# Reworked tensor-engine waits that guard the two shared side PSUM banks around the projection, the sum transposes and the end of each batch

A Trainium2 kernel in raw Bass, reviewed for correctness before it was run.

## The reference

~~~python
import numpy as np
import jax
import jax.numpy as jnp
def _softmax(x, axis=-1):
    return jax.nn.softmax(x, axis=axis)
def _gelu(x):
    return jax.nn.gelu(x, approximate=True)
def _silu(x):
    return jax.nn.silu(x)
def _sigmoid(x):
    return jax.nn.sigmoid(x)
def _layernorm(x, axis=-1, eps=1e-5):
    m = jnp.mean(x, axis=axis, keepdims=True)
    v = jnp.var(x, axis=axis, keepdims=True)
    return (x - m) / jnp.sqrt(v + eps)
def _scatter_add(tgt, idx, src, axis=0):
    return tgt.at[idx].add(src)
def _segment_sum(src, seg, n):
    return jax.ops.segment_sum(src, seg, n)
kernel_name = 'mk_conv_seq_d1_conv_nchw512_4b6f95'
def setup_inputs(seed: int = 0):
    np.random.seed(seed)
    _w = jnp.asarray
    def _rec_inputs():
        import jax
        import jax.numpy as jnp
        _gk = jax.random.key(seed)
        x = -0.0003929 + 0.9999 * jax.random.normal(jax.random.fold_in(_gk, 1), (8, 512, 64, 64), jnp.float32)
        return x
    x = _rec_inputs()
    def _L0_conv_setup():
        import jax, jax.numpy as jnp
        import numpy as np
        LATENT_CH = 64
        def conv1x1(x, w):
            gain = 1.0 / np.sqrt(w.shape[1])
            return jnp.einsum('bchw,oc->bohw', x, w * gain)
        def casual_attention(q, k, v):
            score = jnp.einsum('bcn,bcm->bnm', q, k)
            score = jax.nn.softmax(score, axis=-1)
            return jnp.einsum('bnm,bcm->bnc', score, v)
        key = jax.random.key(seed)
        ks = jax.random.split(key, 8)
        B, C, H, W = (8, 512, 64, 64)
        L, P = (LATENT_CH, 256)
        return {'feature_map': jax.random.normal(ks[0], (B, C, H, W), jnp.float32), 'concepts': jax.random.normal(ks[1], (P, L), jnp.float32), 'w_theta': jax.random.normal(ks[2], (L, C), jnp.float32), 'w_phi': jax.random.normal(ks[3], (L, C), jnp.float32), 'w_g': jax.random.normal(ks[4], (L, C), jnp.float32), 'w_o': jax.random.normal(ks[5], (C, L), jnp.float32), 'gamma_sa': jnp.float32(0.1), 'gamma_moca': jnp.float32(0.1)}
    _L0_conv_all = _L0_conv_setup()
    _L0_conv_in = {k: v for k, v in _L0_conv_all.items() if k in ('concepts', 'w_theta', 'w_phi', 'w_g', 'w_o', 'gamma_sa', 'gamma_moca', )}
    del _L0_conv_all
    return {
        "x": x,
        "L0_conv_concepts": _L0_conv_in["concepts"],
        "L0_conv_w_theta": _L0_conv_in["w_theta"],
        "L0_conv_w_phi": _L0_conv_in["w_phi"],
        "L0_conv_w_g": _L0_conv_in["w_g"],
        "L0_conv_w_o": _L0_conv_in["w_o"],
        "L0_conv_gamma_sa": _L0_conv_in["gamma_sa"],
        "L0_conv_gamma_moca": _L0_conv_in["gamma_moca"],
    }
def reference(x, L0_conv_concepts, L0_conv_w_theta, L0_conv_w_phi, L0_conv_w_g, L0_conv_w_o, L0_conv_gamma_sa, L0_conv_gamma_moca):
    import jax
    import jax.numpy as jnp
    def _L0_conv_ref(feature_map, concepts, w_theta, w_phi, w_g, w_o, gamma_sa, gamma_moca):
        import jax, jax.numpy as jnp
        import numpy as np
        LATENT_CH = 64
        def conv1x1(x, w):
            gain = 1.0 / np.sqrt(w.shape[1])
            return jnp.einsum('bchw,oc->bohw', x, w * gain)
        def casual_attention(q, k, v):
            score = jnp.einsum('bcn,bcm->bnm', q, k)
            score = jax.nn.softmax(score, axis=-1)
            return jnp.einsum('bnm,bcm->bnc', score, v)
        B, C, H, W = feature_map.shape
        L = LATENT_CH
        HW = H * W
        th = conv1x1(feature_map, w_theta).reshape(B, L, HW)
        ph = conv1x1(feature_map, w_phi).reshape(B, L, HW)
        g = conv1x1(feature_map, w_g).reshape(B, L, HW)
        lat = casual_attention(th, ph, g).reshape(B, L, H, W)
        sa_out = gamma_sa * conv1x1(lat, w_o) + feature_map
        enc = conv1x1(sa_out, w_theta).reshape(B, L, HW)
        phi_c = concepts.T[None]
        phi_c = jnp.broadcast_to(phi_c, (B, L, concepts.shape[0]))
        lat2 = casual_attention(enc, phi_c, phi_c).reshape(B, L, H, W)
        out = gamma_moca * conv1x1(lat2, w_o) + sa_out
        return out
    def _gn(v, G=32, eps=1e-5):
        B_, C_, H_, W_ = v.shape
        g = v.reshape(B_, G, C_ // G, H_, W_)
        m = jnp.mean(g, axis=(2, 3, 4), keepdims=True)
        s = jnp.var(g, axis=(2, 3, 4), keepdims=True)
        return ((g - m) / jnp.sqrt(s + eps)).reshape(v.shape)
    def _ln_c(v, eps=1e-6):
        m = jnp.mean(v, axis=1, keepdims=True)
        s = jnp.var(v, axis=1, keepdims=True)
        return (v - m) / jnp.sqrt(s + eps)
    def _ln_t(v, eps=1e-5):
        m = jnp.mean(v, axis=-1, keepdims=True)
        s = jnp.var(v, axis=-1, keepdims=True)
        return (v - m) / jnp.sqrt(s + eps)
    def _to_tokens(v):
        B_, C_, H_, W_ = v.shape
        return v.reshape(B_, C_, H_ * W_).transpose(0, 2, 1)
    def _from_tokens(t, like):
        B_, C_, H_, W_ = like.shape
        return t.transpose(0, 2, 1).reshape(B_, C_, H_, W_)
    x = _L0_conv_ref(x, L0_conv_concepts, L0_conv_w_theta, L0_conv_w_phi, L0_conv_w_g, L0_conv_w_o, L0_conv_gamma_sa, L0_conv_gamma_moca)
    return x
_drawn_inputs = setup_inputs
def setup_inputs(seed=0):
    import zlib
    import numpy as np
    out = dict(_drawn_inputs(seed))
    spreads = {}
    factors = {}
    for name, (base, spread) in spreads.items():
        noise = np.random.default_rng([zlib.crc32(name.encode()), seed]).standard_normal(out[name].shape)
        drawn = base * np.exp(spread * noise) if base else spread * noise
        out[name] = jnp.asarray(drawn.astype(out[name].dtype))
    for name, factor in factors.items():
        out[name] = (out[name] * factor).astype(out[name].dtype)
    return out
~~~

## The kernel before

This version failed with a data race:

~~~text
PsumBankConflict: PSUM bank conflict (core 0): PE WRITE(side_bank1) and the earlier DVE READ(side_bank1) both use PSUM bank 7, partitions 0-31, and nothing orders them: the earlier instruction is DVE instruction #328 and engine PE is only synchronized with DVE instructions through #326. Two engines may not access one 2048-byte PSUM bank within the same 32-partition quadrant at the same time, reads included and whether or not their bytes overlap (here partitions 0-127 on DVE and 0-127 on PE): the bank is one single-ported RAM per partition and the hardware does not arbitrate. On trn2 the NEFF runs to completion and NRT reports TRAINIUM_NC_ERROR_TYPE_PSUM_COLLISION (NRT_EXEC_COMPLETED_WITH_ERR, code 1004), a colliding read can return corrupted data and a colliding Activation or DVE write is mostly dropped; measured for every pairing of a PE write, an Activation read or write and a DVE read or write in one block, clean across quadrants and across banks. Order the two with a semaphore wait, or put them on different banks. (neuron-cc's scheduler fences such pairs, in a pass concourse does not run; Tile serializes the accesses to each PSUM bank.)
Prior Instruction I-4595 : DVE TensorTensor wait:S[lat_stored]>=96 out=[dt.float32@lat_out_set:[[256, 128], [1, 256]]] in=[dt.float32@side_bank1_set:[[512, 128], [65, 4], [1, 64]], dt.float32@inv_set:[[4, 128], [1, 4], [0, 64]]] op=AluOpType.mult  update:S[lat_ready]++1
[cut]
~~~

~~~python
import math
import concourse.bass as bass
from concourse import mybir
from contextlib import ExitStack
BATCH, CH, LATENT, CONCEPTS = 8, 512, 64, 256
PIXELS = 64 * 64
PART = 128
BLOCK = 512
BLOCKS = PIXELS // BLOCK
SUBS = BLOCK // PART
KTILES = CH // PART
KEYTILES = PIXELS // PART
CTILES = CONCEPTS // PART
XSLOTS = 4
NE = 4
MAXES = BLOCKS * SUBS
ENTRIES = MAXES + 1
SHIFT_STEP = 27
SETUP_STEPS = 6
SEARCHED = [min(MAXES, -(-(t + 1) * MAXES // 25)) for t in range(KEYTILES)]
def attention_kernel(nc, x, w_thetaphi, w_g, w_o_t, w_o, concepts_t, concepts, gamma_sa, gamma_moca, consts, out):
    fp32 = mybir.dt.float32
    fp32r = mybir.dt.float32r
    ALU = mybir.AluOpType
    ACT = mybir.ActivationFunctionType
    AX = mybir.AxisListType
    ds = bass.ds
    x_view = x.rearrange("b (k p) n -> b p k n", p=PART)
    out_view = out.rearrange("b (k p) n -> b p k n", p=PART)
    lat_dram = nc.dram_tensor("lat_scratch", (BATCH, PIXELS * LATENT), fp32).ap()
    clat_dram = nc.dram_tensor("clat_scratch", (BATCH, PIXELS * LATENT), fp32).ap()
    lat_store = lat_dram.rearrange("b (j s p c) -> b j p s c", j=BLOCKS, s=SUBS, p=PART)
    clat_store = clat_dram.rearrange("b (j s p c) -> b j p s c", j=BLOCKS, s=SUBS, p=PART)
    lat_load = lat_dram.rearrange("b (l n) -> b l n", l=LATENT)
    clat_load = clat_dram.rearrange("b (l n) -> b l n", l=LATENT)
    ctx = ExitStack()
    with ctx:
        def sb(name, shape, dt=fp32):
            return ctx.enter_context(nc.sbuf_tensor(name, shape, dt))
        def bank(name, shape=(PART, 512)):
            return ctx.enter_context(nc.psum_tensor(name, list(shape), fp32))
        def sem(name):
            return ctx.enter_context(nc.semaphore(name))
        ident = sb("ident", [PART, PART])
        neg_ident = sb("neg_ident", [PART, PART], fp32r)
        two_ident = sb("two_ident", [PART, LATENT], fp32r)
        raw_tp = sb("raw_tp", [PART, KTILES, PART])
        raw_g = sb("raw_g", [PART, KTILES, LATENT])
        raw_o = sb("raw_o", [PART, KTILES, LATENT])
        raw_ot = sb("raw_ot", [PART, CH])
        raw_ct = sb("raw_ct", [PART, CONCEPTS])
        gamma = sb("gamma", [PART, 2])
        w_tp = sb("w_tp", [PART, KTILES, PART])
        w_gs = sb("w_gs", [PART, KTILES, LATENT])
        w_os = sb("w_os", [PART, KTILES, LATENT])
        w_ot_high = sb("w_ot_high", [PART, CH], fp32r)
        w_ot_low = sb("w_ot_low", [PART, CH], fp32r)
        w_to_sum = sb("w_to_sum", [LATENT, LATENT])
        w_to_high = sb("w_to_high", [PART, LATENT], fp32r)
        w_to_low = sb("w_to_low", [PART, LATENT], fp32r)
        ckeys_high = sb("ckeys_high", [PART, CONCEPTS], fp32r)
        ckeys_low = sb("ckeys_low", [PART, CONCEPTS], fp32r)
        cvalues = sb("cvalues", [PART, CTILES, LATENT + 1])
        x_in = sb("x_in", [PART, XSLOTS, KTILES, BLOCK])
        queries = sb("queries", [PART, 2, PIXELS], fp32r)
        queries_shift = sb("queries_shift", [PART, PIXELS], fp32r)
        keys_high = sb("keys_high", [PART, PIXELS], fp32r)
        keys_low = sb("keys_low", [PART, PIXELS], fp32r)
        values = sb("values", [PART, KEYTILES, LATENT + 1])
        search_q = sb("search_q", [PART, 2, BLOCK], fp32r)
        tile_max = sb("tile_max", [PART, SUBS, BLOCKS])
        row_max = sb("row_max", [PART, SUBS], fp32r)
        probs = sb("probs", [PART, NE, BLOCK])
        sums_t = sb("sums_t", [LATENT + 1, BLOCK])
        inv = sb("inv", [PART, SUBS])
        lat_out = sb("lat_out", [PART, SUBS, LATENT])
        lat_in = sb("lat_in", [PART, BLOCK])
        lat_split = sb("lat_split", [PART, BLOCK], fp32r)
        cqueries = sb("cqueries", [PART, BLOCK], fp32r)
        cqueries_shift = sb("cqueries_shift", [PART, BLOCK], fp32r)
        crow_max = sb("crow_max", [PART, SUBS], fp32r)
        cprobs = sb("cprobs", [PART, CTILES, BLOCK])
        csums_t = sb("csums_t", [LATENT + 1, BLOCK])
        cinv = sb("cinv", [PART, SUBS])
        clat_out = sb("clat_out", [PART, SUBS, LATENT])
        mix_in = sb("mix_in", [PART, 2, BLOCK])
        mix = sb("mix", [PART, BLOCK])
        mix_split = sb("mix_split", [PART, BLOCK], fp32r)
        resid = sb("resid", [PART, KTILES, BLOCK])
        score_bank = [bank(f"score_bank{i}") for i in range(2)]
        max_bank = [bank(f"max_bank{i}") for i in range(2)]
        sum_bank = [bank(f"sum_bank{i}") for i in range(2)]
        side_bank = [bank(f"side_bank{i}") for i in range(2)]
        consts_in, weights_in = sem("consts_in"), sem("weights_in")
        x_loaded = [sem(f"x_loaded{i}") for i in range(XSLOTS)]
        search_q_loaded = [sem(f"search_q_loaded{i}") for i in range(2)]
        lat_stored, clat_stored, out_stored = sem("lat_stored"), sem("clat_stored"), sem("out_stored")
        lat_loaded, mix_loaded, resid_loaded = sem("lat_loaded"), sem("mix_loaded"), sem("resid_loaded")
        setup_dve, setup_pe, setup_ready = sem("setup_dve"), sem("setup_pe"), sem("setup_ready")
        thetaphi_ready, values_ready = sem("thetaphi_ready"), sem("values_ready")
        high_ready, low_ready, values_copied = sem("high_ready"), sem("low_ready"), sem("values_copied")
        max_ready, max_taken = sem("max_ready"), sem("max_taken")
        row_max_ready = sem("row_max_ready")
        scores_ready, probs_ready, probs_used = sem("scores_ready"), sem("probs_ready"), sem("probs_used")
        sums_copied, sums_turned = sem("sums_copied"), sem("sums_turned")
        inv_ready, lat_ready = sem("inv_ready"), sem("lat_ready")
        lat_high, lat_low = sem("lat_high"), sem("lat_low")
        enc_ready, enc_high, enc_low = sem("enc_ready"), sem("enc_high"), sem("enc_low")
        cmax_ready, crow_max_ready = sem("cmax_ready"), sem("crow_max_ready")
        cshift_ready, cshift_taken = sem("cshift_ready"), sem("cshift_taken")
        cscores_ready, cprobs_ready = sem("cscores_ready"), sem("cprobs_ready")
        csums_ready, csums_copied, csums_turned = sem("csums_ready"), sem("csums_copied"), sem("csums_turned")
        cinv_ready, clat_ready = sem("cinv_ready"), sem("clat_ready")
        mix_added, mix_high, mix_low = sem("mix_added"), sem("mix_high"), sem("mix_low")
        resid_ready, resid_added = sem("resid_ready"), sem("resid_added")
        raw = lambda ap: ap.bitcast(fp32)
        def block_cols(j):
            return ds(j * BLOCK, BLOCK) if not isinstance(j, int) else slice(j * BLOCK, (j + 1) * BLOCK)
        def q_cols(b, j):
            at = (b % 2) * PIXELS + j * BLOCK
            return ds(at, BLOCK) if not isinstance(at, int) else slice(at, at + BLOCK)
        queries_flat = queries[:, :, :].rearrange("p a n -> p (a n)")
        def schedule(loop, project, attend, finish, tail):
            def batch(b, side):
                project(b)
                attend(b, 0, 0, side, first=True)
                with loop(0, (BLOCKS - 2) // 2) as pair:
                    attend(b, 2 * pair + 1, 1, side)
                    attend(b, 2 * pair + 2, 0, side)
                attend(b, BLOCKS - 1, 1, side, last=True)
                finish(b)
            batch(0, 0)
            batch(1, 1)
            with loop(2, BATCH - 1) as b:
                batch(b, 2)
            batch(BATCH - 1, 2)
            with loop(0, BLOCKS) as j:
                tail(j, True)
            with loop(0, BLOCKS) as j:
                tail(j, False)
        block = ctx.enter_context(nc.Block())
        @block.sync
        def _(sp):
            sp.dma_start(ident[:, :], consts).then_inc(consts_in, 16)
            for dst, src in ((raw_tp[:, :, :], w_thetaphi), (raw_g[:, :, :], w_g), (raw_o[:, :, :], w_o),
                             (cvalues[:, :, 0:LATENT], concepts),
                             (raw_ot[0:64, :], w_o_t), (raw_ot[64:128, :], w_o_t),
                             (raw_ct[0:64, :], concepts_t), (raw_ct[64:128, :], concepts_t),
                             (gamma[:, 0:1], gamma_sa.partition_broadcast(PART)),
                             (gamma[:, 1:2], gamma_moca.partition_broadcast(PART))):
                sp.dma_start(dst, src).then_inc(weights_in, 16)
            def load_x(b, j, slot):
                src = x_view[ds(b, 1), :, :, block_cols(j)].rearrange("a p k n -> (a p) k n")
                sp.dma_start(x_in[:, slot, :, :], src).then_inc(x_loaded[slot], 16)
            for u in range(XSLOTS):
                load_x(0, u, u)
            def load_search_q(b, j, parity):
                sp.dma_start(raw(search_q[:, parity, :]), raw(queries_flat[:, q_cols(b, j)]))\
                  .then_inc(search_q_loaded[parity], 16)
            def project(b):
                for u in range(XSLOTS):
                    sp.wait_ge(values_ready, b * BLOCKS + u + 1)
                    load_x(b, XSLOTS + u, u)
                    if u < 2:
                        sp.wait_ge(low_ready, b * BLOCKS + u + 1)
                        load_search_q(b, u, u)
            def load_next(b, j):
                sp.wait_ge(max_ready, (b * BLOCKS + j + 1) * ENTRIES)
                load_search_q(b, j + 2, j % 2)
            def counted(value):
                return value if isinstance(value, int) else sp.snap(value)
            def load_side(b, j, side):
                n1 = counted((b - 1) * BLOCKS + j)
                n2 = counted((b - 2) * BLOCKS + j)
                if side >= 1:
                    sp.wait_ge(lat_stored, 16 * BLOCKS * b)
                    sp.wait_ge(lat_low, n1)
                    src = lat_load[ds(b - 1, 1), :, block_cols(j)].rearrange("a l n -> (a l) n")
                    sp.dma_start(lat_in[0:64, :], src).then_inc(lat_loaded, 16)
                    sp.dma_start(lat_in[64:128, :], src).then_inc(lat_loaded, 16)
                if side >= 2:
                    load_output(b - 2, j, n2)
            def load_output(b2, j, n2):
                sp.wait_ge(clat_stored, 16 * BLOCKS * (b2 + 1))
                sp.wait_ge(mix_added, n2)
                for half in (0, 64):
                    for i, view in enumerate((lat_load, clat_load)):
                        src = view[ds(b2, 1), :, block_cols(j)].rearrange("a l n -> (a l) n")
                        sp.dma_start(mix_in[half:half + 64, i, :], src).then_inc(mix_loaded, 16)
                sp.wait_ge(out_stored, 16 * n2)
                src = x_view[ds(b2, 1), :, :, block_cols(j)].rearrange("a p k n -> (a p) k n")
                sp.dma_start(resid[:, :, :], src).then_inc(resid_loaded, 16)
            def store_lat(b, j):
                sp.wait_ge(lat_ready, b * BLOCKS + j + 1)
                dst = lat_store[ds(b, 1), ds(j, 1), :, :, :].rearrange("a j p s c -> (a j p) s c")
                sp.dma_start(dst, lat_out[:, :, :]).then_inc(lat_stored, 16)
            def store_clat(b1, j):
                sp.wait_ge(clat_ready, b1 * BLOCKS + j + 1)
                dst = clat_store[ds(b1, 1), ds(j, 1), :, :, :].rearrange("a j p s c -> (a j p) s c")
                sp.dma_start(dst, clat_out[:, :, :]).then_inc(clat_stored, 16)
            def store_out(b2, j):
                sp.wait_ge(resid_added, KTILES * (b2 * BLOCKS + j + 1))
                dst = out_view[ds(b2, 1), :, :, block_cols(j)].rearrange("a p k n -> (a p) k n")
                sp.dma_start(dst, resid[:, :, :]).then_inc(out_stored, 16)
            def attend(b, j, side):
                load_side(b, j, side)
                if j < BLOCKS - 2:
                    load_next(b, j)
                if j == 0 and not (isinstance(b, int) and b == BATCH - 1):
                    sp.wait_ge(values_ready, (b + 1) * BLOCKS)
                    for u in range(XSLOTS):
                        load_x(b + 1, u, u)
                if j > 0:
                    store_lat(b, j - 1)
                if side >= 1:
                    store_clat(b - 1, j)
                if side >= 2:
                    store_out(b - 2, j)
            def tail(j, concept):
                if concept:
                    load_side(BATCH, j, 2)
                    store_clat(BATCH - 1, j)
                    store_out(BATCH - 2, j)
                else:
                    load_output(BATCH - 1, j, counted((BATCH - 1) * BLOCKS + j))
                    store_out(BATCH - 1, j)
            def batch(b, side):
                project(b)
                for j in range(BLOCKS):
                    attend(b, j, side)
                store_lat(b, BLOCKS - 1)
            batch(0, 0)
            batch(1, 1)
            with sp.Fori(2, BATCH - 1) as b:
                batch(b, 2)
            batch(BATCH - 1, 2)
            with sp.Fori(0, BLOCKS) as j:
                tail(j, True)
            with sp.Fori(0, BLOCKS) as j:
                tail(j, False)
            sp.wait_ge(lat_stored, 16 * BATCH * BLOCKS)
            sp.wait_ge(clat_stored, 16 * BATCH * BLOCKS)
            sp.wait_ge(out_stored, 16 * BATCH * BLOCKS)
        @block.scalar
        def _(act):
            def project(b):
                with act.Fori(0, BLOCKS // 2) as pair:
                    for parity in range(2):
                        j = 2 * pair + parity
                        kb = b * BLOCKS + j
                        tp = score_bank[parity]
                        act.wait_ge(thetaphi_ready, kb + 1)
                        nc.scalar.activation(queries_flat[0:64, q_cols(b, j)], tp[0:64, :], ACT.Copy)
                        nc.scalar.activation(keys_high[0:64, block_cols(j)], tp[64:128, :], ACT.Copy)
                        nc.scalar.activation(keys_high[64:128, block_cols(j)], tp[64:128, :], ACT.Copy)
                        nc.scalar.activation(queries_shift[0:64, block_cols(j)], tp[0:64, :], ACT.Copy)\
                            .then_inc(high_ready, 1)
                        act.wait_ge(values_ready, kb + 1)
                        nc.scalar.activation(values[:, ds(j * SUBS, SUBS), 0:LATENT],
                                             side_bank[parity][:, 0:SUBS * LATENT].rearrange("p (s c) -> p s c", s=SUBS),
                                             ACT.Copy).then_inc(values_copied, 1)
            def copy_sums(b, j, parity):
                kb = b * BLOCKS + j
                act.wait_ge(probs_used, (kb + 1) * KEYTILES)
                act.wait_ge(sums_turned, kb)
                nc.scalar.activation(sums_t[:, :], sum_bank[parity][0:LATENT + 1, :], ACT.Copy)\
                    .then_inc(sums_copied, 1)
            def exp_scores(b, j, t):
                n = (b * BLOCKS + j) * KEYTILES + t
                act.wait_ge(scores_ready, n + 1)
                if not (isinstance(n, int) and n < NE):
                    act.wait_ge(probs_used, n - NE + 1)
                nc.scalar.activation(probs[:, t % NE, :], score_bank[t % 2][:, :], ACT.Exp)\
                    .then_inc(probs_ready, 1)
            def concept_step(step, n1):
                if step == "lat":
                    act.wait_ge(lat_loaded, 32 * (n1 + 1))
                    act.wait_ge(enc_ready, n1)
                    nc.scalar.activation(lat_split[:, :], lat_in[:, :], ACT.Copy).then_inc(lat_high, 1)
                if step == "enc":
                    act.wait_ge(enc_ready, n1 + 1)
                    nc.scalar.activation(cqueries[0:64, :], side_bank[0][0:64, :], ACT.Copy)
                    nc.scalar.activation(cqueries_shift[0:64, :], side_bank[0][0:64, :], ACT.Copy)\
                        .then_inc(enc_high, 1)
                if step == "probs":
                    for t in range(CTILES):
                        act.wait_ge(cscores_ready, CTILES * n1 + t + 1)
                        nc.scalar.activation(cprobs[:, t, :], side_bank[1 - t][:, :], ACT.Exp)\
                            .then_inc(cprobs_ready, 1)
                if step == "sums":
                    act.wait_ge(csums_ready, n1 + 1)
                    nc.scalar.activation(csums_t[:, :], side_bank[1][0:LATENT + 1, :], ACT.Copy)\
                        .then_inc(csums_copied, 1)
            def output_step(n2):
                act.wait_ge(mix_added, n2 + 1)
                nc.scalar.activation(mix_split[:, :], mix[:, :], ACT.Copy).then_inc(mix_high, 1)
            def attend(b, j, parity, side, first=False, last=False):
                n = b * BLOCKS + j
                for t in range(KEYTILES):
                    if t == 1 and not first:
                        copy_sums(b, j - 1, 1 - parity)
                    exp_scores(b, j, t)
                    if side >= 1 and t in ACT_CONCEPT:
                        concept_step(ACT_CONCEPT[t], n - BLOCKS)
                    if side >= 2 and t == ACT_OUTPUT:
                        output_step(n - 2 * BLOCKS)
            def tail(j, concept):
                if concept:
                    for step in ("lat", "enc", "probs", "sums"):
                        concept_step(step, (BATCH - 1) * BLOCKS + j)
                    output_step((BATCH - 2) * BLOCKS + j)
                else:
                    output_step((BATCH - 1) * BLOCKS + j)
            schedule(act.Fori, project, attend, lambda b: copy_sums(b, BLOCKS - 1, 1), tail)
        @block.vector
        def _(dve):
            steps = [0]
            def then(ins):
                steps[0] += 1
                ins.then_inc(setup_dve, 1)
                dve.wait_ge(setup_dve, steps[0])
            gain = float(1.0 / math.sqrt(CH))
            out_gain = float(1.0 / math.sqrt(LATENT))
            nc.vector.memset(raw(keys_low[64:128, :]), 0.0)
            nc.vector.memset(raw(queries_shift[64:128, :]), 0.0)
            nc.vector.memset(raw(ckeys_low[64:128, :]), 0.0)
            nc.vector.memset(raw(cqueries_shift[64:128, :]), 0.0)
            nc.vector.memset(values[:, :, LATENT:LATENT + 1], 1.0)
            then(nc.vector.memset(cvalues[:, :, LATENT:LATENT + 1], 1.0))
            nc.vector.memset(raw(keys_low[64:65, :]), 1.0)
            then(nc.vector.memset(raw(ckeys_low[64:65, :]), 1.0))
            dve.wait_ge(consts_in, 16)
            nc.vector.tensor_scalar(neg_ident[:, :], ident[:, :], -1.0, None, ALU.mult)
            nc.vector.tensor_copy(two_ident[0:64, :], ident[0:64, 0:64])
            nc.vector.tensor_copy(two_ident[64:128, :], ident[64:128, 64:128])
            dve.wait_ge(weights_in, 16 * 10)
            nc.vector.tensor_scalar(w_tp[:, :, :], raw_tp[:, :, :], gain, None, ALU.mult)
            then(nc.vector.tensor_scalar(raw_g[:, :, :], raw_g[:, :, :], gain, None, ALU.mult))
            nc.vector.tensor_scalar(w_gs[:, :, :], raw_g[:, :, :], gamma[:, 0:1], None, ALU.mult)
            nc.vector.tensor_scalar(w_os[:, :, :], raw_o[:, :, :], out_gain, None, ALU.mult)
            nc.vector.tensor_scalar(raw_ot[:, :], raw_ot[:, :], out_gain, None, ALU.mult)
            nc.vector.tensor_scalar(cvalues[:, :, 0:LATENT], cvalues[:, :, 0:LATENT], gamma[:, 1:2], None, ALU.mult)
            nc.vector.tensor_copy(ckeys_high[:, :], raw_ct[:, :])
            then(nc.vector.memset(tile_max[:, :, :], 0.0))
            then(nc.vector.tensor_copy(w_ot_high[:, :], raw_ot[:, :]))
            nc.vector.tensor_tensor(w_ot_low[:, :], raw_ot[:, :], raw(w_ot_high[:, :]), ALU.subtract)
            then(nc.vector.tensor_tensor(ckeys_low[0:64, :], raw_ct[0:64, :], raw(ckeys_high[0:64, :]), ALU.subtract))
            assert steps[0] == SETUP_STEPS
            dve.wait_ge(setup_pe, 1)
            nc.vector.tensor_copy(w_to_high[0:64, :], side_bank[0][0:64, 0:LATENT])
            then(nc.vector.tensor_copy(w_to_high[64:128, :], side_bank[0][0:64, 0:LATENT]))
            nc.vector.tensor_tensor(w_to_low[0:64, :], side_bank[0][0:64, 0:LATENT],
                                    raw(w_to_high[0:64, :]), ALU.subtract)
            nc.vector.tensor_tensor(w_to_low[64:128, :], side_bank[0][0:64, 0:LATENT],
                                    raw(w_to_high[0:64, :]), ALU.subtract).then_inc(setup_ready, 1)
            def take_max(b, j, parity, i):
                dve.wait_ge(max_ready, (b * BLOCKS + j) * ENTRIES + i + 1)
                nc.vector.reduce_max(tile_max[:, i % SUBS, i // SUBS:i // SUBS + 1],
                                     max_bank[(parity + i) % 2][:, :], AX.X).then_inc(max_taken, 1)
            def finish_max(b, j, parity):
                kb = b * BLOCKS + j
                dve.wait_ge(max_taken, kb * ENTRIES + MAXES)
                nc.vector.tensor_reduce(row_max[:, :], tile_max[:, :, :], AX.X, ALU.max).then_inc(row_max_ready, 1)
                dve.wait_ge(max_ready, (kb + 1) * ENTRIES)
                nc.vector.tensor_copy(queries_shift[64:65, block_cols(j)],
                                      max_bank[(parity + MAXES) % 2][0:1, :]).then_inc(max_taken, 1)
            def project(b):
                with dve.Fori(0, BLOCKS // 2) as pair:
                    for parity in range(2):
                        j = 2 * pair + parity
                        kb = b * BLOCKS + j
                        tp = score_bank[parity]
                        dve.wait_ge(high_ready, kb + 1)
                        nc.vector.tensor_tensor(queries_flat[64:128, q_cols(b, j)], tp[0:64, :],
                                                raw(queries_flat[0:64, q_cols(b, j)]), ALU.subtract)
                        nc.vector.tensor_tensor(keys_low[0:64, block_cols(j)], tp[64:128, :],
                                                raw(keys_high[64:128, block_cols(j)]), ALU.subtract)\
                            .then_inc(low_ready, 1)
                        for s in range(SUBS):
                            dve.wait_ge(max_ready, b * BLOCKS * ENTRIES + j * SUBS + s + 1)
                            nc.vector.reduce_max(tile_max[:, s, ds(j, 1)], max_bank[s % 2][:, :], AX.X)\
                                .then_inc(max_taken, 1)
                finish_max(b, 0, 0)
            def normalize(b, j):
                kb = b * BLOCKS + j
                turned = side_bank[1][:, 0:SUBS * (LATENT + 1)].rearrange("p (s c) -> p s c", s=SUBS)
                dve.wait_ge(sums_turned, kb + 1)
                nc.vector.reciprocal(inv[:, :], turned[:, :, LATENT]).then_inc(inv_ready, 1)
                dve.wait_ge(inv_ready, kb + 1)
                dve.wait_ge(lat_stored, 16 * kb)
                nc.vector.tensor_tensor(lat_out[:, :, :], turned[:, :, 0:LATENT],
                                        inv[:, :].unsqueeze(2).to_broadcast([PART, SUBS, LATENT]), ALU.mult)\
                    .then_inc(lat_ready, 1)
            def concept_step(step, n1):
                if step == "lat":
                    dve.wait_ge(lat_high, n1 + 1)
                    nc.vector.tensor_tensor(lat_split[64:128, :], lat_in[64:128, :], raw(lat_split[64:128, :]),
                                            ALU.subtract).then_inc(lat_low, 1)
                if step == "enc":
                    dve.wait_ge(enc_high, n1 + 1)
                    nc.vector.tensor_tensor(cqueries[64:128, :], side_bank[0][0:64, :], raw(cqueries[0:64, :]),
                                            ALU.subtract).then_inc(enc_low, 1)
                if step == "max":
                    for i in range(2):
                        dve.wait_ge(cmax_ready, 2 * n1 + i + 1)
                        nc.vector.tensor_reduce(crow_max[:, 2 * i:2 * i + 2],
                                                side_bank[i][:, :].rearrange("p (s m) -> p s m", s=2),
                                                AX.X, ALU.max).then_inc(crow_max_ready, 1)
                if step == "shift":
                    dve.wait_ge(cshift_ready, n1 + 1)
                    nc.vector.tensor_copy(cqueries_shift[64:65, :], side_bank[0][0:1, :]).then_inc(cshift_taken, 1)
                if step == "normalize":
                    turned = side_bank[0][:, 0:SUBS * (LATENT + 1)].rearrange("p (s c) -> p s c", s=SUBS)
                    dve.wait_ge(csums_turned, n1 + 1)
                    nc.vector.reciprocal(cinv[:, :], turned[:, :, LATENT]).then_inc(cinv_ready, 1)
                    dve.wait_ge(cinv_ready, n1 + 1)
                    dve.wait_ge(clat_stored, 16 * n1)
                    nc.vector.tensor_tensor(clat_out[:, :, :], turned[:, :, 0:LATENT],
                                            cinv[:, :].unsqueeze(2).to_broadcast([PART, SUBS, LATENT]), ALU.mult)\
                        .then_inc(clat_ready, 1)
            def output_step(step, n2):
                if step == "mix":
                    dve.wait_ge(mix_loaded, 64 * (n2 + 1))
                    nc.vector.tensor_tensor(mix[:, :], mix_in[:, 0, :], mix_in[:, 1, :], ALU.add)\
                        .then_inc(mix_added, 1)
                if step == "low":
                    dve.wait_ge(mix_high, n2 + 1)
                    nc.vector.tensor_tensor(mix_split[64:128, :], mix[64:128, :], raw(mix_split[64:128, :]),
                                            ALU.subtract).then_inc(mix_low, 1)
                if step in (0, 2):
                    for k in (step, step + 1):
                        if k == 0:
                            dve.wait_ge(resid_loaded, 16 * (n2 + 1))
                        dve.wait_ge(resid_ready, KTILES * n2 + k + 1)
                        nc.vector.tensor_tensor(resid[:, k, :], resid[:, k, :], side_bank[1 - k % 2][:, :], ALU.add)\
                            .then_inc(resid_added, 1)
            def attend(b, j, parity, side, first=False, last=False):
                n = b * BLOCKS + j
                done = 0
                for t in range(KEYTILES):
                    if not last:
                        for i in range(done, SEARCHED[t]):
                            take_max(b, j + 1, 1 - parity, i)
                        done = SEARCHED[t]
                        if t == SHIFT_STEP:
                            finish_max(b, j + 1, 1 - parity)
                    if t == TURN_STEP and not first:
                        normalize(b, j - 1)
                    if side >= 1 and t in DVE_CONCEPT:
                        concept_step(DVE_CONCEPT[t], n - BLOCKS)
                    if side >= 2 and t in DVE_OUTPUT:
                        output_step(DVE_OUTPUT[t], n - 2 * BLOCKS)
            def tail(j, concept):
                if concept:
                    for step in ("lat", "enc", "max", "shift", "normalize"):
                        concept_step(step, (BATCH - 1) * BLOCKS + j)
                for step in ("mix", "low", 0, 2):
                    output_step(step, (BATCH - 2 if concept else BATCH - 1) * BLOCKS + j)
            schedule(dve.Fori, project, attend, lambda b: normalize(b, BLOCKS - 1), tail)
        @block.tensor
        def _(pe):
            mm = nc.tensor.matmul
            pe.wait_ge(setup_dve, SETUP_STEPS)
            for k in range(KTILES):
                last = mm(side_bank[0][0:64, 0:LATENT], w_os[:, k, :], w_tp[:, k, 0:LATENT],
                          start=k == 0, stop=k == KTILES - 1)
            last.then_inc(setup_pe, 1)
            pe.wait_ge(setup_ready, 1)
            def search_tile(entry, which, s, parity, keys):
                if not (isinstance(entry, int) and entry < 2):
                    pe.wait_ge(max_taken, entry - 1)
                mm(max_bank[which][:, :], search_q[:, parity, s * PART:(s + 1) * PART], keys,
                   start=True, stop=True).then_inc(max_ready, 1)
            def shift_row(b, j, parity):
                kb = b * BLOCKS + j
                pe.wait_ge(row_max_ready, kb + 1)
                pe.wait_ge(max_taken, kb * ENTRIES + MAXES)
                for s in range(SUBS):
                    last = mm(max_bank[(parity + MAXES) % 2][0:1, s * PART:(s + 1) * PART],
                              row_max[:, s:s + 1], neg_ident[:, :], start=True, stop=True)
                last.then_inc(max_ready, 1)
            def project_half(b, h):
                for u in range(XSLOTS):
                    j = h * XSLOTS + u
                    kb = b * BLOCKS + j
                    parity = u % 2
                    start = isinstance(kb, int) and kb < 2
                    pe.wait_ge(x_loaded[u], 16 * (b * (BLOCKS // XSLOTS) + h + 1))
                    if not start:
                        pe.wait_ge(low_ready, kb - 1)
                    for k in range(KTILES):
                        last = mm(score_bank[parity][:, :], w_tp[:, k, :], x_in[:, u, k, :],
                                  start=k == 0, stop=k == KTILES - 1)
                    last.then_inc(thetaphi_ready, 1)
                    if not start:
                        pe.wait_ge(values_copied, kb - 1)
                    for s in range(SUBS):
                        for k in range(KTILES):
                            last = mm(side_bank[parity][:, s * LATENT:(s + 1) * LATENT],
                                      x_in[:, u, k, s * PART:(s + 1) * PART], w_gs[:, k, :],
                                      start=k == 0, stop=k == KTILES - 1)
                    last.then_inc(values_ready, 1)
                    pe.wait_ge(search_q_loaded[0], 16 * (b * (BLOCKS // 2) + 1))
                    pe.wait_ge(high_ready, kb + 1)
                    for s in range(SUBS):
                        search_tile(b * BLOCKS * ENTRIES + j * SUBS + s, s % 2, s, 0, keys_high[:, block_cols(j)])
            def project(b):
                if isinstance(b, int) and b == 0:
                    for h in range(BLOCKS // XSLOTS):
                        project_half(b, h)
                else:
                    pe.wait_ge(lat_ready, b * BLOCKS)
                    if not isinstance(b, int) or b > 1:
                        pe.wait_ge(clat_ready, (b - 1) * BLOCKS)
                    if not isinstance(b, int) or b > 2:
                        pe.wait_ge(resid_added, KTILES * BLOCKS * (b - 2))
                    with pe.Fori(0, BLOCKS // XSLOTS) as h:
                        project_half(b, h)
                shift_row(b, 0, 0)
            def score(b, j, t):
                mm(score_bank[t % 2][:, :], keys_high[:, t * PART:(t + 1) * PART], queries_flat[:, q_cols(b, j)],
                   start=True, stop=False)
                mm(score_bank[t % 2][:, :], keys_low[:, t * PART:(t + 1) * PART], queries_shift[:, block_cols(j)],
                   start=False, stop=True).then_inc(scores_ready, 1)
            def turn(b, j):
                kb = b * BLOCKS + j
                pe.wait_ge(sums_copied, kb + 1)
                for s in range(SUBS):
                    last = nc.tensor.transpose(side_bank[1][:, s * (LATENT + 1):(s + 1) * (LATENT + 1)],
                                               sums_t[:, s * PART:(s + 1) * PART],
                                               ident[0:LATENT + 1, 0:LATENT + 1])
                last.then_inc(sums_turned, 1)
            def concept_step(step, b1, j):
                n1 = b1 * BLOCKS + j
                if step == "enc":
                    pe.wait_ge(lat_low, n1 + 1)
                    mm(side_bank[0][0:64, :], w_to_high[:, :], lat_split[:, :], start=True, stop=False)
                    mm(side_bank[0][0:64, :], w_to_low[:, :], lat_split[:, :], start=False, stop=False)
                    mm(side_bank[0][0:64, :], two_ident[:, :], queries_flat[:, q_cols(b1, j)],
                       start=False, stop=True).then_inc(enc_ready, 1)
                if step == "max":
                    pe.wait_ge(enc_low, n1 + 1)
                    for i in range(2):
                        for h in range(2):
                            s = 2 * i + h
                            last = mm(side_bank[i][:, h * CONCEPTS:(h + 1) * CONCEPTS],
                                      cqueries[:, s * PART:(s + 1) * PART], ckeys_high[:, :], start=True, stop=True)
                        last.then_inc(cmax_ready, 1)
                if step == "shift":
                    pe.wait_ge(crow_max_ready, 2 * (n1 + 1))
                    for s in range(SUBS):
                        last = mm(side_bank[0][0:1, s * PART:(s + 1) * PART], crow_max[:, s:s + 1],
                                  neg_ident[:, :], start=True, stop=True)
                    last.then_inc(cshift_ready, 1)
                if step == "scores":
                    pe.wait_ge(cshift_taken, n1 + 1)
                    for t in range(CTILES):
                        mm(side_bank[1 - t][:, :], ckeys_high[:, t * PART:(t + 1) * PART], cqueries[:, :],
                           start=True, stop=False)
                        mm(side_bank[1 - t][:, :], ckeys_low[:, t * PART:(t + 1) * PART], cqueries_shift[:, :],
                           start=False, stop=True).then_inc(cscores_ready, 1)
                if step == "sums":
                    pe.wait_ge(cprobs_ready, CTILES * (n1 + 1))
                    for t in range(CTILES):
                        last = mm(side_bank[1][0:LATENT + 1, :], cvalues[:, t, :], cprobs[:, t, :],
                                  start=t == 0, stop=t == CTILES - 1)
                    last.then_inc(csums_ready, 1)
                if step == "turn":
                    pe.wait_ge(csums_copied, n1 + 1)
                    for s in range(SUBS):
                        last = nc.tensor.transpose(side_bank[0][:, s * (LATENT + 1):(s + 1) * (LATENT + 1)],
                                                   csums_t[:, s * PART:(s + 1) * PART],
                                                   ident[0:LATENT + 1, 0:LATENT + 1])
                    last.then_inc(csums_turned, 1)
            def output_step(step, n2):
                for k in (step, step + 1):
                    if k == 0:
                        pe.wait_ge(mix_low, n2 + 1)
                    else:
                        pe.wait_ge(resid_added, KTILES * n2 + k - 1) if k >= 2 else None
                    mm(side_bank[1 - k % 2][:, :], w_ot_high[:, k * PART:(k + 1) * PART], mix_split[:, :],
                       start=True, stop=False)
                    mm(side_bank[1 - k % 2][:, :], w_ot_low[:, k * PART:(k + 1) * PART], mix_split[:, :],
                       start=False, stop=True).then_inc(resid_ready, 1)
            def attend(b, j, parity, side, first=False, last=False):
                kb = b * BLOCKS + j
                if first:
                    pe.wait_ge(low_ready, (b + 1) * BLOCKS)
                    pe.wait_ge(values_copied, (b + 1) * BLOCKS)
                    pe.wait_ge(max_taken, (b * BLOCKS + 1) * ENTRIES)
                    for t in range(2):
                        score(b, 0, t)
                done = 0
                for t in range(KEYTILES):
                    n = kb * KEYTILES + t
                    pe.wait_ge(probs_ready, n + 1)
                    if t == 0 and not (isinstance(b, int) and b == 0 and first):
                        pe.wait_ge(sums_copied, kb - 1)
                    mm(sum_bank[parity][0:LATENT + 1, :], values[:, t, :], probs[:, t % NE, :],
                       start=t == 0, stop=t == KEYTILES - 1).then_inc(probs_used, 1)
                    if t + 2 < KEYTILES:
                        score(b, j, t + 2)
                    elif not last:
                        if t + 2 == KEYTILES:
                            pe.wait_ge(max_taken, (kb + 2) * ENTRIES)
                        score(b, j + 1, t + 2 - KEYTILES)
                    if not last:
                        if t == 0:
                            pe.wait_ge(search_q_loaded[1 - parity], next_loaded(b, j, parity))
                        for i in range(done, SEARCHED[t]):
                            search_tile((kb + 1) * ENTRIES + i, (1 - parity + i) % 2, i % SUBS, 1 - parity,
                                        keys_high[:, (i // SUBS) * BLOCK:(i // SUBS + 1) * BLOCK])
                        done = SEARCHED[t]
                        if t == SHIFT_STEP:
                            shift_row(b, j + 1, 1 - parity)
                    if t == TURN_STEP - 1 and not first:
                        if side >= 2:
                            pe.wait_ge(resid_added, KTILES * (kb - 2 * BLOCKS))
                        turn(b, j - 1)
                    if side >= 1 and t in PE_CONCEPT:
                        if PE_CONCEPT[t] == "enc" and not (isinstance(b, int) and first):
                            pe.wait_ge(clat_ready, kb - BLOCKS)
                            if side >= 2:
                                pe.wait_ge(resid_added, KTILES * (kb - 2 * BLOCKS))
                        if PE_CONCEPT[t] == "max":
                            pe.wait_ge(lat_ready, kb)
                        concept_step(PE_CONCEPT[t], b - 1, j)
                    if side >= 2 and t in PE_OUTPUT:
                        if PE_OUTPUT[t] == 0:
                            pe.wait_ge(clat_ready, kb - BLOCKS + 1)
                            pe.wait_ge(csums_copied, kb - BLOCKS + 1)
                        output_step(PE_OUTPUT[t], kb - 2 * BLOCKS)
            def next_loaded(b, j, parity):
                half = (j + 1) // 2 if isinstance(j, int) else ((j + 1) // 2)
                return 16 * (b * (BLOCKS // 2) + half + 1)
            def finish(b):
                turn(b, BLOCKS - 1)
            def tail(j, concept):
                n1 = (BATCH - 1) * BLOCKS + j
                n2 = (BATCH - 2 if concept else BATCH - 1) * BLOCKS + j
                pe.wait_ge(resid_added, KTILES * n2)
                if concept:
                    pe.wait_ge(lat_ready, BATCH * BLOCKS)
                    pe.wait_ge(clat_ready, n1)
                    for step in ("enc", "max", "shift", "scores", "sums", "turn"):
                        concept_step(step, BATCH - 1, j)
                    pe.wait_ge(clat_ready, n1 + 1)
                for step in (0, 2):
                    output_step(step, n2)
            schedule(pe.Fori, project, attend, finish, tail)
TURN_STEP = 4
PE_CONCEPT = {6: "enc", 9: "max", 12: "shift", 14: "scores", 17: "sums", 19: "turn"}
ACT_CONCEPT = {4: "lat", 7: "enc", 15: "probs", 18: "sums"}
DVE_CONCEPT = {5: "lat", 8: "enc", 10: "max", 13: "shift", 20: "normalize"}
PE_OUTPUT = {22: 0, 25: 2}
ACT_OUTPUT = 11
DVE_OUTPUT = {9: "mix", 14: "low", 23: 0, 26: 2}
def kernel(x, L0_conv_concepts, L0_conv_w_theta, L0_conv_w_phi, L0_conv_w_g, L0_conv_w_o,
           L0_conv_gamma_sa, L0_conv_gamma_moca):
    import numpy as np
    import concourse.bacc as bacc
    from concourse import mybir
    from concourse.bass_utils import run_bass_kernel_spmd
    def by_partition(a):
        return np.ascontiguousarray(a.reshape(-1, PART, a.shape[1]).transpose(1, 0, 2))
    x = np.ascontiguousarray(x)
    theta, phi, g, w_o = (np.asarray(a) for a in (L0_conv_w_theta, L0_conv_w_phi, L0_conv_w_g, L0_conv_w_o))
    concepts = np.asarray(L0_conv_concepts)
    arrays = {
        "x": x.reshape(BATCH, CH, PIXELS),
        "w_thetaphi": by_partition(np.concatenate([theta, phi], axis=0).T),
        "w_g": by_partition(g.T),
        "w_o_t": np.ascontiguousarray(w_o.T),
        "w_o": by_partition(w_o),
        "concepts_t": np.ascontiguousarray(concepts.T),
        "concepts": by_partition(concepts),
        "gamma_sa": np.asarray(L0_conv_gamma_sa).reshape(1),
        "gamma_moca": np.asarray(L0_conv_gamma_moca).reshape(1),
        "consts": np.eye(PART, dtype=np.float32),
    }
    nc = bacc.Bacc("TRN2", target_bir_lowering=False, num_devices=1)
    args = {n: nc.dram_tensor(f"in_{n}", a.shape, mybir.dt.from_np(a.dtype), kind="ExternalInput").ap()
            for n, a in arrays.items()}
    out = nc.dram_tensor("out_0", (BATCH, CH, PIXELS), mybir.dt.float32, kind="ExternalOutput").ap()
    attention_kernel(nc, out=out, **args)
    r = run_bass_kernel_spmd(nc, [{f"in_{n}": a for n, a in arrays.items()}], core_ids=[0])
    return r.results[0]["out_0"].reshape(x.shape)
~~~

## The change

The two `side_bank` PSUM banks are shared by the value projection, the softmax-sum transposes, the concept attention and the output projection. The change makes the tensor engine wait for the vector engine's previous reads before each transpose into `side_bank[1]`, including the one that closes a batch. It also moves the batch-start waits from the head of `project` to just before the first writes of the side banks, so that the theta/phi matmuls of the next batch can start while the vector engine still normalises the last block.

~~~diff
--- before.py
+++ after.py
@@ -493,8 +493,14 @@
                                   start=k == 0, stop=k == KTILES - 1)
                     last.then_inc(thetaphi_ready, 1)
                     if not start:
                         pe.wait_ge(values_copied, kb - 1)
+                    if u < 2 and not (isinstance(b, int) and b == 0):
+                        pe.wait_ge(lat_ready, b * BLOCKS)
+                        if not isinstance(b, int) or b > 1:
+                            pe.wait_ge(clat_ready, (b - 1) * BLOCKS)
+                        if not isinstance(b, int) or b > 2:
+                            pe.wait_ge(resid_added, KTILES * BLOCKS * (b - 2))
                     for s in range(SUBS):
                         for k in range(KTILES):
                             last = mm(side_bank[parity][:, s * LATENT:(s + 1) * LATENT],
                                       x_in[:, u, k, s * PART:(s + 1) * PART], w_gs[:, k, :],
@@ -508,13 +514,8 @@
                 if isinstance(b, int) and b == 0:
                     for h in range(BLOCKS // XSLOTS):
                         project_half(b, h)
                 else:
-                    pe.wait_ge(lat_ready, b * BLOCKS)
-                    if not isinstance(b, int) or b > 1:
-                        pe.wait_ge(clat_ready, (b - 1) * BLOCKS)
-                    if not isinstance(b, int) or b > 2:
-                        pe.wait_ge(resid_added, KTILES * BLOCKS * (b - 2))
                     with pe.Fori(0, BLOCKS // XSLOTS) as h:
                         project_half(b, h)
                 shift_row(b, 0, 0)
             def score(b, j, t):
@@ -524,8 +525,9 @@
                    start=False, stop=True).then_inc(scores_ready, 1)
             def turn(b, j):
                 kb = b * BLOCKS + j
                 pe.wait_ge(sums_copied, kb + 1)
+                pe.wait_ge(lat_ready, kb)
                 for s in range(SUBS):
                     last = nc.tensor.transpose(side_bank[1][:, s * (LATENT + 1):(s + 1) * (LATENT + 1)],
                                                sums_t[:, s * PART:(s + 1) * PART],
                                                ident[0:LATENT + 1, 0:LATENT + 1])
@@ -633,8 +635,10 @@
             def next_loaded(b, j, parity):
                 half = (j + 1) // 2 if isinstance(j, int) else ((j + 1) // 2)
                 return 16 * (b * (BLOCKS // 2) + half + 1)
             def finish(b):
+                if not isinstance(b, int) or b > 1:
+                    pe.wait_ge(resid_added, KTILES * BLOCKS * (b - 1))
                 turn(b, BLOCKS - 1)
             def tail(j, concept):
                 n1 = (BATCH - 1) * BLOCKS + j
                 n2 = (BATCH - 2 if concept else BATCH - 1) * BLOCKS + j
~~~

## The check

The check is the build for the chip, then a run in the instruction-level simulator with its race detector on. The run must end, and the outputs must be finite and agree with the reference within bounds. The ways it can end:

A. it passes
B. a data race: two accesses to the same memory (SBUF, PSUM or DRAM) that nothing orders, a PSUM bank conflict among them
C. a semaphore race: a wait that different increments can meet, or an increment or clear that is not ordered with a wait and can change what the wait sees
D. deadlock or hang: instructions wait on each other for ever, whether the build finds the cycle, the simulator stops, or the run times out
E. NaN or inf turns up in an output or on the way
F. wrong values: finite, but they differ from the reference by more than the check allows
G. a read of memory that was never written or still holds another tile's data, or an access out of bounds
H. the build refuses the kernel: no space, an operand or instruction that the hardware rules do not allow, or a check of the builder such as low-precision accumulation
I. the chip stops the program with an error

## The review, before the run

**The reported conflict.** The prior read waits `lat_stored>=96`, so it is `normalize(0, 6)`. The PE write that can meet it is `turn(0, 7)` in `finish`. In earlier blocks PE waits on `max_taken` values that DVE issues after `normalize`. The last block has no search, so nothing ordered the two. `pe.wait_ge(lat_ready, kb)` with kb = 7 requires seven normalisations, 0 to 6, which closes it. In general `turn(kb)` waits for block kb-1, in batch 0 the previous DVE reader of that tile.

**`finish` for batches with output work.** The last DVE read of `side_bank[1]` may be the residual add of n2 = 8(b-2)+7. After it `resid_added` is 4·8·(b-1), exactly the new wait: b=2 gives 32 and b=7 gives 192. Batch 1 has no output step. Its last foreign reader of that bank is ACT's `csums_t` copy, covered by `csums_copied` in the concept `turn`.

**Moved waits in `project_half`.** Between the old and new positions PE writes only `score_bank`.
- ACT's exps of the previous batch are covered, because PE waited `probs_ready` through t=31.
- Projection reads are covered by `low_ready >= kb-1`.
- ACT may now rewrite `queries`, `keys_high` and `queries_shift` earlier. It waits `thetaphi_ready`, behind every PE read of the old batch, and the search DMAs were awaited by PE.
- The waits sit before the first `side_bank` write at u=0, so both banks are covered. The repeats at u=1 and h=1 do no harm.
- Counts are right: `lat_ready` 8b, `clat_ready` 8(b-1), `resid_added` 32(b-2), which is 0 for b=2.

**Deadlock.** `lat_ready >= 8b` needs `normalize(b-1,7)`, which precedes DVE's `project(b)`. That needs `store_lat(b-1,6)`, which SP issues in its `attend(b-1,7)`, before `project(b)`. `resid_added` in `finish` needs DVE step 26, fed by PE step 25. No cycle appears. `turn(b,0)` waits 8b, already met.

**Paths the earlier run never reached (batch 1 onward).** The `side_bank` chain by step:
- enc: `clat_ready` and `resid_added`; for integer b on the first block, the project waits and `values_copied` cover it.
- max: `lat_ready >= kb` and `enc_low`, which carries ACT's reads through `enc_high`.
- shift: `crow_max_ready`. scores: `cshift_taken`. sums: `cprobs_ready`. concept turn: `csums_copied`.
- output 0 and 1: `clat_ready` and `csums_copied`. Output 2 and 3: `resid_added` at 4·n2+1 and 4·n2+2, matching alternating banks.
- tail: `resid_added` 4·n2, `lat_ready` 64, `clat_ready` n1.

ACT and DVE reads of bank 0 in "enc" are serial through `enc_high`.

**SBUF reuse.**
- `lat_in` is reloaded after `lat_low >= n1`, and `mix_in` after `mix_added >= n2`.
- `resid` is reloaded after `out_stored >= 16*n2`.
- `lat_split` is rewritten after `enc_ready >= n1`.
- `mix_split` is safe because DVE saw `resid_ready` of the previous block before the next `mix_added`.
- `lat_out` and `clat_out` wait for their stores.

**DMA counts.** `lat_loaded` takes two increments of 16 against waits of 32; `mix_loaded` takes four against 64. No later group is issued before the earlier one is consumed, so partial counts cannot satisfy a wait.

**Max banks across batches.** Entry parity holds, since 8·33 = 264 is even.

**Layout and numerics.** The scratch is written as (pixel, channel) and read as (l, n), which matches the reference's raw reshape, after whole-batch store waits. Gains and gammas are folded once. Score matmuls drop only the low×low term. The ones columns and zeroed rows 64–127 are initialised.

**Build.** The new waits use expressions of the same kind as existing ones, so operand legality is unchanged.

**Least trusted place.** The two side banks in batches 2 to 7, where four PE uses, ACT and DVE share them under register-valued waits that the earlier run did not execute. Each pair worked through above has a wait.

Chances: A 0.76, B 0.10, C 0.03, D 0.04, E 0.01, F 0.03, G 0.01, H 0.01, I 0.01.

Forecast: A

## The result

The version passed the check.

## Why

**What the earlier run decides.** The failed version names a DVE read of `side_bank1` with `wait:S[lat_stored]>=96`. `normalize` waits `16 * kb`, so this is block 6 of batch 0.

A count of DVE engine instructions agrees. Setup gives 26, `project(0)` gives 4·2·6 = 48, its `finish_max` gives 2, seven searched blocks give 7·34 = 238, and `normalize` of blocks 0 to 5 gives 12. That is 326. The reciprocal of block 6 is 327 and the multiply is #328.

The report says "engine PE is only synchronized with DVE instructions through #326". Instruction 326 is the shift-row copy of block 7. PE waits for it with `pe.wait_ge(max_taken, (kb + 2) * ENTRIES)` at kb = 6, which is 264.

PE's next write of that bank in code order is `turn(0, 7)` in `finish`. Block 7 has no search, so no later `max_taken` wait carried PE past #328.

**The wait in `turn`.** `pe.wait_ge(lat_ready, kb)` with kb = 7 needs the increment on #328 itself. In batch 0's earlier blocks the `max_taken` wait already ordered the pair. From batch 1 on, the concept step "max" runs `pe.wait_ge(lat_ready, kb)` before `turn(b, 7)`. So block 7 of batch 0 is the trip that needed the new line. Writing `kb + 1` would have hung, because that `normalize` waits `sums_turned` from this same `turn`.

**The wait in `finish`.** In batch b ≥ 2 the last output step has n2 = 8(b-2)+7. DVE reads bank 1 at k = 2 and bank 0 at k = 3. PE's own waits in `output_step` reach only 4·n2 + 2, while bank 1 is free at 4·n2 + 3. The new `pe.wait_ge(resid_added, KTILES * BLOCKS * (b - 1))` asks for 4·n2 + 4 = 32(b-1), one more than needed. With `b` in place of `b - 1`, batch 2 would wait for 64 when only 32 increments can arrive, and hang. Without the line, the k = 2 read and the transposes would be unordered from batch 2 on. That variant is not run.

**The moved waits.** Between the old place and the new one PE writes only `score_bank`. Its old readers are the last two exps, and PE has waited `probs_ready` through t = 31. Each remaining wait names a reader:
- `lat_ready` at 8b covers `normalize(b-1, 7)`, which reads bank 1, in every batch from 1.
- `clat_ready` at 8(b-1) names the last concept `normalize` of batch b-1, which reads bank 0. No PE wait in batch 1 reaches that read, but DVE issues it before `normalize(b-1, 7)`, so `lat_ready` at 8b already covers it. In batches with output work the output step has also waited for the same count.
- `resid_added` at 32(b-2) now repeats the wait in `finish(b-1)`.

The block stands at u = 0 before the first `side_bank` write. Under `u == 1` alone, batch 2 would write bank 0 with nothing to order it after that concept read.

**No cycle.** Every awaited increment comes from DVE work whose PE input is already issued: the `turn` of the awaited block for `lat_ready`, the concept `turn` for `clat_ready`, and the k = 2 and 3 matmuls for `resid_added`.

**Not settled.** The three edits ran together, so the need for the second and third rests on counting. The time gained by moving the waits is not measured.

## On a chip

By the Trainium skill's page "PSUM — Partial Sum Buffer", the hardware does not arbitrate a bank collision, so these semaphore orders are also what protects a chip run. What stays open includes accuracy, since the skill's page "ScalarE: Activation LUTs" gives `Exp` a measured error of up to 165 ULP on trn2, and whether the earlier start of the theta/phi matmuls saves time. No chip run is shown.

## The review in hindsight

The review was right. The deciding step was to read `lat_stored>=96` as `normalize(0, 6)`, to find `turn(0, 7)` as PE's next write of that bank, and to see that the last block has no search and so no `max_taken` wait. It then carried the same question into batches the failed run never reached, and computed 32(b-1) for the residual reads before `finish`.

One argument is coarser than the code. It presents the `lat_ready` wait in `turn` as a general guard and does not say that from batch 1 this wait repeats the one of the concept "max" step. It also does not say that the moved `resid_added` wait now repeats the one in `finish`, nor that `lat_ready` at 8b already covers the read that the moved `clat_ready` names. None of this changes the forecast. It would have shown more sharply which trips depend on which line.

## What to carry to other kernels

When engines share a PSUM bank, look first at the trips that skip work, such as the last block or the first batch: a wait that orders the bank by accident may belong to the skipped work, as `max_taken` did here. After one reported conflict, list every later PE write to that bank with the last access before it by each other engine, since the run stopped before it reached the others. When a wait is moved, name what the engine writes and signals between the old and new places, and check that each awaited count can be reached from work already issued.
